# A change to a kernel

A Trainium2 kernel in raw Bass. Each change is traced through the code before it is run; then its result is given, and at the end why.

## The inputs

From the reference program:

~~~python
kernel_name = 'mk_seq_preln_d1_jaxref_r8_9956cf'
_drawn_inputs = setup_inputs
def setup_inputs(seed: int=0):
    np.random.seed(seed)
    _w = jnp.asarray
    def _L0_attn_setup():
        import jax, jax.numpy as jnp
        import numpy as np
        NUM_HEADS = 16
        EPS = 1e-06
        def _split_heads(t, h):
            b, s, d = t.shape
            return t.reshape(b, s, h, d // h).transpose(0, 2, 1, 3)
        key = jax.random.key(seed)
        ks = jax.random.split(key, 6)
        b, s, d = (4, 512, 128)
        scale = 1.0 / np.sqrt(d)
        return {'x': jax.random.normal(ks[0], (b, s, d), dtype=jnp.float32), 'wq': jax.random.normal(ks[1], (d, d), dtype=jnp.float32) * scale, 'wk': jax.random.normal(ks[2], (d, d), dtype=jnp.float32) * scale, 'wv': jax.random.normal(ks[3], (d, d), dtype=jnp.float32) * scale, 'wo': jax.random.normal(ks[4], (d, d), dtype=jnp.float32) * scale, 'bo': jnp.zeros((d,), dtype=jnp.float32)}
    _L0_attn_in = _L0_attn_setup()
    def _L0_ffn_setup():
        import jax, jax.numpy as jnp
        import numpy as np
        D_MODEL = 128
        N_EXPERTS = 16
        TOP_K = 2
        EXPERT_DIM = 128
        SHARED_DIM = 256
        B, T = (2, 128)
        key = jax.random.key(seed)
        ks = jax.random.split(key, 7)
        std = 0.02
        return {'x': jax.random.normal(ks[0], (B, T, D_MODEL), dtype=jnp.float32), 'router_w': jax.random.normal(ks[1], (N_EXPERTS, D_MODEL), dtype=jnp.float32) * std, 'gate_up_w': jax.random.normal(ks[2], (N_EXPERTS, D_MODEL, 2 * EXPERT_DIM), dtype=jnp.float32) * std, 'down_w': jax.random.normal(ks[3], (N_EXPERTS, EXPERT_DIM, D_MODEL), dtype=jnp.float32) * std, 'shared_gate_w': jax.random.normal(ks[4], (SHARED_DIM, D_MODEL), dtype=jnp.float32) * std, 'shared_up_w': jax.random.normal(ks[5], (SHARED_DIM, D_MODEL), dtype=jnp.float32) * std, 'shared_down_w': jax.random.normal(ks[6], (D_MODEL, SHARED_DIM), dtype=jnp.float32) * std}
    _L0_ffn_in = _L0_ffn_setup()
    _d = {'L0_attn_x': _L0_attn_in['x'], 'L0_attn_wq': _L0_attn_in['wq'], 'L0_attn_wk': _L0_attn_in['wk'], 'L0_attn_wv': _L0_attn_in['wv'], 'L0_attn_wo': _L0_attn_in['wo'], 'L0_attn_bo': _L0_attn_in['bo'], 'L0_ffn_router_w': _L0_ffn_in['router_w'], 'L0_ffn_gate_up_w': _L0_ffn_in['gate_up_w'], 'L0_ffn_down_w': _L0_ffn_in['down_w'], 'L0_ffn_shared_gate_w': _L0_ffn_in['shared_gate_w'], 'L0_ffn_shared_up_w': _L0_ffn_in['shared_up_w'], 'L0_ffn_shared_down_w': _L0_ffn_in['shared_down_w']}
    _x0 = _d['L0_attn_x']
    _d['L0_attn_x'] = jax.random.normal(jax.random.fold_in(jax.random.key(seed), 1), (16, 256, 128), dtype=_x0.dtype)
    del _x0
    return _d
def setup_inputs(seed=0):
    import zlib
    import numpy as np
    out = dict(_drawn_inputs(seed))
    spreads = {'L0_attn_bo': (0.0, 0.1)}
    factors = {'L0_attn_wq': 3.425,
     'L0_ffn_router_w': 8.0,
     'L0_ffn_gate_up_w': 8.0,
     'L0_ffn_down_w': 8.0,
     'L0_ffn_shared_gate_w': 6.899,
     'L0_ffn_shared_up_w': 6.837,
     'L0_ffn_shared_down_w': 6.81}
    for name, (base, spread) in spreads.items():
        noise = np.random.default_rng([zlib.crc32(name.encode()), seed]).standard_normal(out[name].shape)
        drawn = base * np.exp(spread * noise) if base else spread * noise
        out[name] = jnp.asarray(drawn.astype(out[name].dtype))
    for name, factor in factors.items():
        out[name] = (out[name] * factor).astype(out[name].dtype)
    return out
~~~

## The kernel

This version passes the check below. Parts that the changes do not touch are left out, as marked.

~~~python
import concourse.bass as bass
from concourse import mybir
from contextlib import ExitStack
P = 128
D = 128
HEADS = 16
HD = D // HEADS
BATCHES, SEQ = 16, 256
TOKENS = BATCHES * SEQ
EXPERTS, TOP_K = 16, 2
EXP_DIM = 128
SHARED = 256
LN_EPS, ATT_EPS = 1e-5, 1e-6
QUAD = 4
QTOK = QUAD * P
NQ = TOKENS // QTOK
# ... lines 17 to 44 stand in the diff
F_SG = EXPERTS * F_EXP
F_SU = F_SG + SHARED
# ... lines 47 to 53 stand in the diff
    x_v = x.rearrange("(q b p j) c -> q p b (j c)", b=SPQ, p=P, j=2)
    out_v = out.rearrange("(q b p j) c -> q p b (j c)", b=SPQ, p=P, j=2)
    with ExitStack() as ctx:
        def sb(name, shape, dt=F32):
            return ctx.enter_context(nc.sbuf_tensor(name, shape, dt))
        def pb(name, shape):
            return ctx.enter_context(nc.psum_tensor(name, shape, F32))
        def sem(name):
            return ctx.enter_context(nc.semaphore(name))
        routed = nc.dram_tensor("routed", ((EXPERTS + 1) * REGION, ROW), F32, kind="Internal").ap()
        results = nc.dram_tensor("results", (PAIRS, D), F32, kind="Internal").ap()
        res_v = results.rearrange("(q b p j k) c -> q p b (j k c)", b=SPQ, p=P, j=2, k=TOP_K)
        X = sb("X", [P, NQ * QTOK])
        X1 = sb("X1", [P, NQ * QTOK])
        ZT = sb("ZT", [P, NQ * QTOK])
        WA = sb("WA", [P, W_ALL])
        WF = sb("WF", [P, F_ALL])
        CN = sb("CN", [P, C_ALL])
        TOK = sb("TOK", [P, NQ * QUAD * TOP_K], U32)
# ... lines 73 to 75 left out
        ones = sb("ones", [P, P], BF16)
        tri = sb("tri", [P, P], BF16)
        eps = sb("eps", [P, 1])
        ident = CN[:, C_IDENT:C_IDENT + P]
# ... lines 80 to 82 left out
        ZB = sb("ZB", [P, NQ * QUAD * TOP_K * ROW])
        Z = ZB[:, :].rearrange("p (q t k r) -> p q t k r", q=NQ, t=QUAD, k=TOP_K)
# ... lines 85 to 88 left out
        rq = sb("rq", [P, QTOK])
        eq = sb("eq", [P, QTOK])
# ... lines 91 to 104 left out
        top_i = sb("top_i", [P, QUAD, 8], U32)
# ... lines 106 to 108 left out
        chosen_all = sb("chosen_all", [P, EXPERTS], BF16)
        slot = sb("slot", [P, QUAD, EXPERTS])
        slot_k = sb("slot_k", [P, QUAD, TOP_K, EXPERTS])
# ... lines 112 to 135 stand in the diff
        pKV = pb("pKV", [P, 2, 256])
        pN = pb("pN", [P, QUAD, 256])
        pZ = pb("pZ", [P, 512])
        pO = pN[:, 0:2, :].rearrange("p a c -> p (a c)")
# ... lines 140 to 155 stand in the diff
        c_ln, c_y, c_n1, c_n2 = sem("c_ln"), sem("c_y"), sem("c_n1"), sem("c_n2")
        a_T, a_xT, a_q, a_kv = sem("a_T"), sem("a_xT"), sem("a_q"), sem("a_kv")
        a_rk, a_ek, a_rq, a_eq, a_v = sem("a_rk"), sem("a_ek"), sem("a_rq"), sem("a_eq"), sem("a_v")
        a_kf, a_qf = sem("a_kf"), sem("a_qf")
        b_kv, b_mask, b_num = sem("b_kv"), sem("b_mask"), sem("b_num")
        b_den, b_rden, b_att = sem("b_den"), sem("b_rden"), sem("b_att")
        b_T, b_aT, b_wo = sem("b_T"), sem("b_aT"), sem("b_wo")
        c_x1, c_stats, c_aggr, c_rstd = sem("c_x1"), sem("c_stats"), sem("c_aggr"), sem("c_rstd")
        c_z, c_zdup, c_T, c_zT = sem("c_z"), sem("c_zdup"), sem("c_T"), sem("c_zT")
        c_lg, c_top, c_idx = sem("c_lg"), sem("c_top"), sem("c_idx")
        c_oh, c_ch, c_rank, c_chq, c_cha = sem("c_oh"), sem("c_ch"), sem("c_rank"), sem("c_chq"), sem("c_cha")
# ... lines 167 to 179 stand in the diff
        def wait(eng, semaphore, count):
            if not isinstance(count, int) or count > 0:
                eng.wait_ge(semaphore, count)
        def quad(t, q):
            return t[:, bass.ds(q * QTOK, QTOK)]
# ... lines 185 to 187 left out
            return q if q < 2 else q // 2 + 1
        def wait_apart(eng, semaphore, count):
            eng.wait_ge(semaphore, count)
# ... lines 191 to 204 stand in the diff
            for q in range(NQ):
                sp.dma_start(quad(X, q).rearrange("p (b f) -> p b f", b=SPQ), x_v[q]).then_inc(s_x[q], 16)
# ... lines 207 to 234 stand in the diff
        def _(pool):
            for q in range(NQ):
                pool.wait_ge(c_rows, q + 1)
                pool.wait_ge(c_pay, q + 1)
                wait_apart(pool, c_zdup, q + 1)
                for t in range(QUAD):
                    for k in range(TOP_K):
# ... lines 242 to 257 stand in the diff
            act.dma_start(WA[:, :], w_att).then_inc(s_wa, 16)
            act.dma_start(TOK[:, :], tokid).then_inc(s_tok, 16)
            def rstd(mv, rs, aggr, ln, y, q, tiles=range(QUAD)):
# ... lines 261 to 264 left out
                nc.scalar.activation(rs[:, 1, t], rs[:, 0, t], ACT.Exp, scale=-0.5).then_inc(y, 1)
            act.preload_act_table_set("natural_log_exp_and_others")
            def norm1(q):
                act.wait_ge(a_shift, unit_of(q) + 1)
                wait(act, a_T, q - 1)
                for t in range(QUAD):
                    i = nc.scalar.activation(XN[:, q % 2, t, :], X[:, bass.ds(q * QTOK + t * D, D)], ACT.Identity,
                                             bias=a_rs[:, 5, bass.ds(q * QUAD + t, 1)],
                                             scale=a_rs[:, 4, bass.ds(q * QUAD + t, 1)])
                i.then_inc(a_norm, 1)
            def tokens_t(q):
                act.wait_ge(a_T, q + 1)
                wait(act, a_q, q - 1)
                nc.scalar.copy(XNT[:, q % 2, :], pT[:, :]).then_inc(a_xT, 1)
            def step(s):
                this, att_, last, coming = has(s, 0), has(s, 1), has(s, 2), has(s, -1)
# ... lines 281 to 284 left out
                if this:
                    act.wait_ge(a_kv, s + 1)
                    nc.scalar.activation(rk[:, :, :], pKVN[:, :, 0:D], ACT.Relu, scale=-1.0).then_inc(a_rk, 1)
                    wait(act, b_kv, s - 1)
                    nc.scalar.copy(V[:, s % 2, :, 0:D], pKVN[:, :, D:2 * D]).then_inc(a_v, 1)
                    act.wait_ge(a_rk, s + 1)
                    wait(act, a_kf, s)
                    nc.scalar.activation(ek[:, :, :], rk[:, :, :], ACT.Exp, scale=-1.0).then_inc(a_ek, 1)
                    act.wait_ge(a_q, s + 1)
                    nc.scalar.activation(rq[:, :], pQ[:, :], ACT.Relu, scale=-1.0).then_inc(a_rq, 1)
                if last:
                    act.wait_ge(c_T, s - 1)
                    nc.scalar.copy(quad(ZT, s - 2), pZ[:, :]).then_inc(c_zT, 1)
                if this:
                    act.wait_ge(a_rq, s + 1)
                    wait(act, a_qf, s)
                    nc.scalar.activation(eq[:, :], rq[:, :], ACT.Exp, scale=-1.0).then_inc(a_eq, 1)
# ... lines 302 to 306 left out
                if att_:
                    q = s - 1
                    act.wait_ge(b_T, q + 1)
                    wait(act, b_wo, q)
                    nc.scalar.copy(attT[:, :], pAT).then_inc(b_aT, 1)
                if last:
                    q = s - 2
# ... lines 314 to 319 stand in the diff
                    tokens_t(s + 1)
            rstd(a_mv, a_rs, a_aggr, a_ln, a_y, 0, unit(0))
            norm1(0)
# ... lines 323 to 360 stand in the diff
                act.wait_ge(c_out, q + 1)
                act.dma_start(out_v[q], quad(X1, q).rearrange("p (b f) -> p b f", b=SPQ)).then_inc(s_out, 16)
            act.wait_ge(s_out, 16 * NQ)
        @block.vector
# ... lines 365 to 376 stand in the diff
                i.then_inc(stats, 1)
            def bn_aggr(stat, mv, stats, aggr, q, tiles=range(QUAD)):
# ... lines 379 to 382 left out
            def newton1(mv, rs, y, n1, q, tiles=range(QUAD)):
                t = slice(tiles.start, tiles.stop)
                dve.wait_ge(y, q + 1)
                nc.vector.scalar_tensor_tensor(rs[:, 2, t], mv[:, t, 1], LN_EPS, rs[:, 1, t], ALU.add, ALU.mult).then_inc(n1, 1)
            def newton2(rs, n1, n2, q, tiles=range(QUAD)):
                t = slice(tiles.start, tiles.stop)
                dve.wait_ge(n1, q + 1)
                nc.vector.scalar_tensor_tensor(rs[:, 3, t], rs[:, 2, t], -0.5, rs[:, 1, t], ALU.mult, ALU.mult).then_inc(n2, 1)
            def newton3(rs, n2, rstd, q, tiles=range(QUAD)):
                t = slice(tiles.start, tiles.stop)
                dve.wait_ge(n2, q + 1)
                nc.vector.scalar_tensor_tensor(rs[:, 4, t], rs[:, 3, t], 1.5, rs[:, 1, t], ALU.add, ALU.mult).then_inc(rstd, 1)
            def shift1(u):
                t = slice(unit(u).start, unit(u).stop)
                dve.wait_ge(a_rstd, u + 1)
                nc.vector.scalar_tensor_tensor(a_rs[:, 5, t], a_mv[:, t, 0], -1.0, a_rs[:, 4, t], ALU.mult, ALU.mult).then_inc(a_shift, 1)
            def residual(q):
                dve.wait_ge(b_wo, q + 1)
                nc.vector.tensor_tensor(quad(X1, q), pO, quad(X, q), ALU.add).then_inc(c_x1, 1)
# ... lines 402 to 407 left out
            def mask(q):
                dve.wait_ge(b_kv, q + 1)
                wait(dve, b_num, q)
# ... lines 411 to 413 left out
                nc.vector.tensor_tensor(
                    KV[:, :, D:RK], pKV[:, :, D:D + 1].to_broadcast([P, SPQ, HEADS]),
                    CN[:, C_MASK + D:C_MASK + RK].unsqueeze(1).to_broadcast([P, SPQ, HEADS]),
                    ALU.mult).then_inc(b_mask, 1)
            def attend1(q):
                dve.wait_ge(b_num, q + 1)
                nc.vector.tensor_scalar(den[:, :, :], pN[:, :, D:RK], ATT_EPS, None, ALU.add).then_inc(b_den, 1)
                dve.wait_ge(b_den, q + 1)
                nc.vector.reciprocal(rden[:, :, :], den[:, :, :]).then_inc(b_rden, 1)
            def attend2(q):
                dve.wait_ge(b_rden, q + 1)
                wait(dve, b_T, q)
                nc.vector.tensor_tensor(
                    att[:, :, :].rearrange("p t (h d) -> p t h d", d=HD),
                    pN[:, :, 0:D].rearrange("p t (h d) -> p t h d", d=HD),
                    rden[:, :, :].unsqueeze(3).to_broadcast([P, QUAD, HEADS, HD]), ALU.mult).then_inc(b_att, 1)
# ... lines 430 to 490 left out
            def step(s):
                this, att_, last, tail = has(s, 0), has(s, 1), has(s, 2), has(s, 3)
# ... lines 493 to 525 left out
                if last:
                    route(s - 2)
            def bias_parts():
                dve.wait_ge(s_bo, 16)
                with nc.allow_low_precision("three bfloat16 parts that add up to the float32 number"):
                    nc.vector.tensor_copy(bo_part[0][:, :], bo_row[:, :]).then_inc(s_parts, 1)
                    dve.wait_ge(s_parts, 1)
                    nc.vector.tensor_tensor(bo_rest[:, 0, :], bo_row[:, :], bo_part[0][:, :], ALU.subtract).then_inc(s_parts, 1)
                    dve.wait_ge(s_parts, 2)
                    nc.vector.tensor_copy(bo_part[1][:, :], bo_rest[:, 0, :]).then_inc(s_parts, 1)
                    dve.wait_ge(s_parts, 3)
                    nc.vector.tensor_tensor(bo_rest[:, 1, :], bo_rest[:, 0, :], bo_part[1][:, :], ALU.subtract).then_inc(s_parts, 1)
                    dve.wait_ge(s_parts, 4)
                    nc.vector.tensor_copy(bo_part[2][:, :], bo_rest[:, 1, :]).then_inc(s_parts, 1)
            statistics(0)
            dve.wait_ge(s_cn, 16)
            nc.vector.tensor_copy(tri[:, :], CN[:, C_TRI:C_TRI + P]).then_inc(s_tri, 1)
            newton(0)
            bias_parts()
            statistics(1)
            newton(1)
            dve.wait_ge(s_tok, 16)
            nc.vector.tensor_copy(Z[:, :, :, :, D].bitcast(U32),
                                  TOK[:, :].rearrange("p (q t k) -> p q t k", q=NQ, t=QUAD))
# ... lines 550 to 564 stand in the diff
                nc.vector.tensor_tensor(sh_h[:, :], pSU[pair], sh_s[:, :], ALU.mult).then_inc(h_h, 1)
            def shared_add(i):
                dve.wait_ge(h_d, i + 1)
# ... lines 568 to 608 stand in the diff
                        shared_h(it + (AHEAD - 1))
                    if j == 9:
# ... lines 611 to 624 stand in the diff
                x1 = quad(X1, q).rearrange("p (t c) -> p t c", t=QUAD)
                nc.vector.tensor_tensor(x1, x1, y_of[:, q, :, 0, :], ALU.add).then_inc(c_sum, 1)
                dve.wait_ge(c_sum, q + 1)
                nc.vector.tensor_tensor(x1, x1, y_of[:, q, :, 1, :], ALU.add).then_inc(c_out, 1)
            def due(k):
                return min(NQ, max(0, 2 * k - 5))
# ... lines 631 to 638 left out
            for q in range(due(HALVES - 1 - AFTER), NQ):
                total(q)
        @block.tensor
        def _(pe):
# ... lines 643 to 646 left out
            pe.wait_ge(s_ones, 1)
# ... lines 648 to 650 left out
            def shared_gu_part(i, part, pair=0):
                f, w0, bank = part // 2, (F_SG, F_SU)[part % 2], (pSG, pSU)[part % 2][pair]
                if part == 0:
                    wait(pe, h_h, i - 1 if isinstance(i, int) else i)
# ... lines 655 to 658 left out
            def shared_d_part(i, t):
                if t == 0:
                    pe.wait_ge(h_h, i + 1)
                    wait(pe, h_add, i)
# ... lines 663 to 674 left out
            def tokens_t(q):
                pe.wait_ge(a_norm, q + 1)
                wait(pe, a_xT, q)
# ... lines 678 to 715 left out
            def logits(q):
                pe.wait_ge(c_zT, q + 1)
                for t in range(QUAD):
                    at = q * QTOK + t * P
# ... lines 720 to 736 left out
            def ranks(q):
                pe.wait_ge(s_tri, 1)
                pe.wait_ge(c_ch, q + 1)
                wait(pe, c_cha, q)
# ... lines 741 to 747 left out
            def step(s):
                this, att_, last, coming = has(s, 0), has(s, 1), has(s, 2), has(s, -1)
                filling, draining = s < 2, s >= NQ
# ... lines 751 to 765 left out
                if s == NQ + 1:
                    pe.wait_ge(c_x1, NQ)
# ... lines 768 to 776 left out
                if att_:
                    if filling:
                        hold(pZ, 3)
                    att_t(s - 1)
                if last:
                    if draining:
                        hold(pT, 3)
# ... lines 784 to 786 left out
                if last:
                    if draining:
                        hold(pT, 6)
                    ranks(s - 2)
            step(-1)
            for s in range(NQ + 2):
                step(s)
# ... lines 794 to 815 stand in the diff
                        shared_gu_part(it + (AHEAD - 1), j - 1)
                    if 7 <= j <= 8:
# ... lines 818 to 842 stand in the diff
                    shared_gu(i + 2)
            pe.wait_ge(t_table, 2)
# ... lines 845 to 859 stand in the diff
            for i in range(AFTER, HALVES):
                shared_d(i)
                if i + 2 < HALVES:
                    shared_gu(i + 2)
def kernel(L0_attn_x, L0_attn_wq, L0_attn_wk, L0_attn_wv, L0_attn_wo, L0_attn_bo, L0_ffn_router_w,
           L0_ffn_gate_up_w, L0_ffn_down_w, L0_ffn_shared_gate_w, L0_ffn_shared_up_w, L0_ffn_shared_down_w):
    import numpy as np
    import concourse.bacc as bacc
    from concourse.bass_utils import run_bass_kernel_spmd
    f32 = np.float32
    t = lambda a: np.asarray(a).T
    w_att = np.ascontiguousarray(np.concatenate(
        [t(L0_attn_wq), t(L0_attn_wk), t(L0_attn_wv), t(L0_attn_wo), t(L0_ffn_router_w)], axis=1))
    experts = np.concatenate([np.asarray(L0_ffn_gate_up_w), np.asarray(L0_ffn_down_w)], axis=2)
    experts = experts.transpose(1, 0, 2).reshape(P, -1)
    s_down = t(L0_ffn_shared_down_w).reshape(SHARED // P, P, D).transpose(1, 0, 2).reshape(P, -1)
    w_ffn = np.ascontiguousarray(np.concatenate(
        [experts, t(L0_ffn_shared_gate_w), t(L0_ffn_shared_up_w), s_down], axis=1))
    i, c = np.arange(P)[:, None], np.arange(P)[None, :]
    e = np.arange(EXPERTS)[None, :]
    consts = np.zeros((P, C_ALL), f32)
    consts[:, C_IDENT:C_IDENT + P] = i == c
    consts[:, C_TRI:C_TRI + P] = i < c
# ... lines 883 to 892 stand in the diff
        "x": np.ascontiguousarray(np.asarray(L0_attn_x).reshape(TOKENS, D)),
        "w_att": w_att,
        "bo": np.ascontiguousarray(np.asarray(L0_attn_bo).reshape(1, D)),
        "w_ffn": w_ffn,
        "consts": consts,
        "tokid": tokid.astype(np.uint32),
# ... lines 899 to 904 left out
    return r.results[0]["out"].reshape(BATCHES, SEQ, D)
~~~

## The check

Each version is built for the chip and then run in the instruction-level simulator with its race detector on. The run must end, and the outputs must be finite and agree with the reference within bounds. A version can fail by a data race, a semaphore race, a deadlock, NaN or inf, wrong values, a read of memory that it has not written, or a refusal by the build. The simulator fills memory that was never written with NaN and refuses most reads of bytes that still belong to an earlier tile.

## Change 1, to the kernel above

~~~diff
--- before.py
+++ after.py
@@ -17,28 +17,31 @@
 SPQ = QTOK // SEQ
 RK = D + HEADS
 REGION = TOKENS + P
-REGION_BLOCKS = REGION // P
 ROW = D + 2
-SKIP = 1 << 20
 PAIRS = TOP_K * TOKENS
-MAX_BLOCKS = PAIRS // P + EXPERTS - 1
+BLOCKS = PAIRS // P
+MAX_ITEMS = BLOCKS + EXPERTS - 1
 BODY = 16
-TURNS = -(-MAX_BLOCKS // BODY)
-BLOCKS = TURNS * BODY
+TURNS = -(-MAX_ITEMS // BODY)
+ITEMS = TURNS * BODY
 HALF = 2 * P
 HALVES = TOKENS // HALF
-AHEAD = 7
+AHEAD = 5
 AFTER = AHEAD + TURNS - 1
-ACT_PADS = 6
-LEAD = 4
+LEAD = 5
 PARTS = 3
-PAD_PARTS = 16
+PAD_ROWS = 8
+YROW = D + 2
+T_ROW, T_EXP, T_Y = 0, 1, 2
 C_IDENT, C_TRI, C_MASK = 0, P, 2 * P
 C_IOTA = C_MASK + RK
 C_BASE = C_IOTA + EXPERTS
 C_SLOT = C_BASE + EXPERTS
 C_CUM = C_SLOT + 1
-C_ALL = C_CUM + 2 * EXPERTS
+C_STRICT = C_CUM + EXPERTS
+C_ONE = C_STRICT + EXPERTS
+C_BLOCK = C_ONE + EXPERTS
+C_ALL = C_BLOCK + BLOCKS
 W_Q, W_KV, W_O, W_R = 0, D, 3 * D, 4 * D
 W_ALL = 4 * D + EXPERTS
 F_EXP = 2 * EXP_DIM + D
@@ -47,7 +50,7 @@
 F_SD = F_SU + SHARED
 F_ALL = F_SD + SHARED // P * D
 def preln_block(nc, x, w_att, bo, w_ffn, consts, tokid, out):
-    assert BODY % 2 == 0 and AHEAD % 2 == 1 and P == D == EXP_DIM
+    assert BODY % 2 == 0 and AHEAD % 2 == 1 and P == D == EXP_DIM and BLOCKS % PAD_ROWS == 0
     F32, BF16 = mybir.dt.float32, mybir.dt.bfloat16
     U32, I32 = mybir.dt.uint32, mybir.dt.int32
     ALU, ACT, AX = mybir.AluOpType, mybir.ActivationFunctionType, mybir.AxisListType
@@ -112,24 +115,28 @@
         ROWS = sb("ROWS", [P, NQ, QUAD, TOP_K], U32)
         gate_e = sb("gate_e", [P, QUAD, TOP_K])
         gate_1 = sb("gate_1", [P, QUAD, TOP_K])
-        pad = sb("pad", [PAD_PARTS, P // PAD_PARTS, ROW])
+        pad = sb("pad", [P, PAD_ROWS, ROW])
         pad_at = sb("pad_at", [1, EXPERTS], I32)
-        nb_a = sb("nb_a", [EXPERTS, P], I32)
-        nb_b = sb("nb_b", [EXPERTS, P], I32)
-        nb = sb("nb", [EXPERTS, P])
+        cnt_e = sb("cnt_e", [EXPERTS, P])
+        ends_a = sb("ends_a", [EXPERTS, 2, P], I32)
+        ends_b = sb("ends_b", [EXPERTS, 2, P], I32)
+        top_b = sb("top_b", [EXPERTS, P])
+        split = sb("split", [EXPERTS, P])
         before = sb("before", [P, EXPERTS])
-        before_nb = sb("before_nb", [P, EXPERTS])
-        blk = sb("blk", [P, 3])
-        table_f = sb("table_f", [P, 2])
-        table_b = sb("table_b", [1, LEAD + P], I32)
-        table_e = sb("table_e", [1, LEAD + P], I32)
+        before_v = sb("before_v", [P, 2, EXPERTS])
+        item = sb("item", [P, 3])
+        item_b = sb("item_b", [P, 1])
+        item_r = sb("item_r", [P, 2])
+        within = sb("within", [P, BLOCKS], BF16)
+        table_f = sb("table_f", [P, 3])
+        table = sb("table", [1, 3, LEAD + P], I32)
+        done = sb("done", [1, BLOCKS], I32)
         XS = sb("XS", [P, BODY, ROW])
-        Y = sb("Y", [P, BODY, D])
+        Y = sb("Y", [P, (BLOCKS + 1) * YROW])
         xhT = sb("xhT", [P, 2, 2, P])
         sg = sb("sg", [P, 2, EXP_DIM])
         h = sb("h", [P, 2, EXP_DIM])
-        sh_s = sb("sh_s", [P, 2 * HALF])
-        sh_h = sb("sh_h", [P, 2 * HALF])
+        sh_s, sh_h = rq, eq
         pT = pb("pT", [P, 512])
         pQ = pb("pQ", [P, 512])
         pKVN = pb("pKVN", [P, QUAD, 256])
@@ -140,16 +147,16 @@
         pAT = pKV[:, :, :].rearrange("p a c -> p (a c)")
         pL = pZ[:, 0:QUAD * EXPERTS].rearrange("p (t e) -> p t e", e=EXPERTS)
         pR = pZ[:, 128:128 + QUAD * EXPERTS].rearrange("p (t e) -> p t e", e=EXPERTS)
-        pXH = pT[:, 0:2 * P].rearrange("p (a c) -> p a c", a=2)
+        pXH = pT[:, :].rearrange("p (b a c) -> p b a c", b=2, a=2)
         pGU = [pQ, pZ]
-        pY = pKVN[:, 0, 0:D]
+        pY = [pKVN[:, 0, 0:D], pKVN[:, 1, 0:D]]
         pSG = [pKVN[:, 2:4, :].rearrange("p a c -> p (a c)"), pQ]
         pSU = [pN[:, 0:2, :].rearrange("p a c -> p (a c)"), pN[:, 2:4, :].rearrange("p a c -> p (a c)")]
         pSD = pAT[:, 0:2 * D]
         s_cn, s_tok, s_wa, s_wf = sem("s_cn"), sem("s_tok"), sem("s_wa"), sem("s_wf")
         waited = sem("waited")
         s_x = [sem(f"s_x{q}") for q in range(NQ)]
-        s_ones, s_pad, s_tri, s_bo, s_parts = sem("s_ones"), sem("s_pad"), sem("s_tri"), sem("s_bo"), sem("s_parts")
+        s_ones, s_tri, s_bo, s_parts = sem("s_ones"), sem("s_tri"), sem("s_bo"), sem("s_parts")
         a_stats, a_aggr, a_rstd, a_norm = sem("a_stats"), sem("a_aggr"), sem("a_rstd"), sem("a_norm")
         a_ln, a_y, a_n1, a_n2 = sem("a_ln"), sem("a_y"), sem("a_n1"), sem("a_n2")
         a_shift = sem("a_shift")
@@ -167,13 +174,14 @@
         c_slot, c_slotk, c_rows = sem("c_slot"), sem("c_slotk"), sem("c_rows")
         c_ge, c_g1, c_pay = sem("c_ge"), sem("c_g1"), sem("c_pay")
         scat = [sem("scat0"), sem("scat1")]
-        t_cnt, t_nba, t_nbb, t_nb, t_cum = sem("t_cnt"), sem("t_nba"), sem("t_nbb"), sem("t_nb"), sem("t_cum")
-        t_v, t_tab, t_row, t_table, t_pad, t_pads = (sem("t_v"), sem("t_tab"), sem("t_row"),
-                                                     sem("t_table"), sem("t_pad"), sem("t_pads"))
+        t_cnt, t_cnts, t_end, t_int, t_shift, t_split = (sem("t_cnt"), sem("t_cnts"), sem("t_end"), sem("t_int"),
+                                                         sem("t_shift"), sem("t_split"))
+        t_cum, t_v, t_tab, t_row, t_table = sem("t_cum"), sem("t_v"), sem("t_tab"), sem("t_row"), sem("t_table")
+        t_pad, t_still, t_pads, t_zero = sem("t_pad"), sem("t_still"), sem("t_pads"), sem("t_zero")
         xs = [sem(f"xs{j}") for j in range(BODY)]
-        ysc = [sem(f"ysc{j}") for j in range(BODY // 2)]
+        ysc = [sem(f"ysc{j}") for j in range(4)]
         s_T, s_xhT, s_gu, s_silu, s_h = sem("s_T"), sem("s_xhT"), sem("s_gu"), sem("s_silu"), sem("s_h")
-        s_D, s_y = sem("s_D"), sem("s_y")
+        s_D, s_acc = sem("s_D"), sem("s_acc")
         h_gu, h_silu, h_h, h_d, h_add = sem("h_gu"), sem("h_silu"), sem("h_h"), sem("h_d"), sem("h_add")
         yl = [sem(f"yl{q}") for q in range(NQ)]
         c_sum, c_out, s_out = sem("c_sum"), sem("c_out"), sem("s_out")
@@ -191,14 +199,10 @@
             eng.sem_inc(waited, 1)
         def has(s, lag):
             return 0 <= s - lag < NQ
-        def values(eng, row, start, count, most):
+        def values(eng, row, most):
             return nc.values_load_multi_w_load_instructions(
-                row[0:1, bass.ds(start, count)], engines=(eng.engine,), min_val=0, max_val=most,
+                row, engines=(eng.engine,), min_val=0, max_val=most,
                 skip_runtime_bounds_check_because="the table is clamped where it is made")[1]
-        def pads(eng, first, count):
-            for at in values(eng, pad_at, first, count, EXPERTS * REGION - P):
-                eng.dma_start(routed[bass.ds(at, P), :].rearrange("(p r) c -> p r c", p=PAD_PARTS),
-                              pad[:, :, :]).then_inc(t_pads, 16)
         block = ctx.enter_context(nc.Block())
         @block.sync
         def _(sp):
@@ -207,28 +211,35 @@
                 if q == 0:
                     sp.dma_start(bo_row[:, :], bo).then_inc(s_bo, 16)
             sp.dma_start(WF[:, :], w_ffn).then_inc(s_wf, 16)
-            sp.wait_ge(s_pad, 1)
-            sp.dma_start(routed[EXPERTS * REGION:EXPERTS * REGION + P, :].rearrange("(p r) c -> p r c", p=PAD_PARTS),
-                         pad[:, :, :]).then_inc(t_pads, 16)
+            sp.wait_ge(t_pad, 1)
+            for g in range(EXPERTS + 1):
+                sp.dma_start(routed[g * REGION:g * REGION + P, :].rearrange("(p r) c -> p r c", r=PAD_ROWS),
+                             pad[0:P // PAD_ROWS, :, :]).then_inc(t_still, 16)
+            sp.dma_start(Y[:, 0:BLOCKS * YROW].rearrange("p (a f) -> p a f", f=PAD_ROWS * ROW),
+                         pad[:, :, :].rearrange("p r c -> p (r c)").unsqueeze(1)
+                         .to_broadcast([P, BLOCKS // PAD_ROWS, PAD_ROWS * ROW])).then_inc(t_zero, 16)
+            sp.dma_start(Y[:, BLOCKS * YROW:], pad[:, 0, :]).then_inc(t_zero, 16)
+            sp.wait_ge(t_still, 16 * (EXPERTS + 1))
             sp.wait_ge(t_pad, 2)
-            pads(sp, 0, EXPERTS - ACT_PADS)
-            def places(it):
-                return values(sp, table_b, it * BODY + LEAD, BODY, EXPERTS * REGION_BLOCKS)
-            def load(it, at):
+            for at in values(sp, pad_at[0:1, :], EXPERTS * REGION):
+                sp.dma_start(routed[bass.ds(at, P), :], pad[:, 0, :]).then_inc(t_pads, 16)
+            def rows(it):
+                return values(sp, table[0:1, T_ROW, bass.ds(it * BODY + LEAD, BODY)], EXPERTS * REGION)
+            def load(it, at, first):
                 for j in range(BODY):
-                    if j % 2 == 0:
-                        wait(sp, ysc[j // 2], it * 32)
-                    sp.dma_start(XS[:, j, :], routed[bass.ds(at[j] * P, P), :]).then_inc(xs[j], 16)
+                    if j % 2 == 0 and not first:
+                        sp.wait_ge(s_acc, it * BODY + (j + 2 - BODY))
+                    sp.dma_start(XS[:, j, :], routed[bass.ds(at[j], P), :]).then_inc(xs[j], 16)
             sp.wait_ge(t_table, 2)
-            at = places(0)
-            sp.wait_ge(t_pads, 16 * (EXPERTS + 1))
+            at = rows(0)
+            sp.wait_ge(t_pads, 16 * EXPERTS)
             for s_ in scat:
                 sp.wait_ge(s_, 16 * QUAD * TOP_K * NQ // 2)
-            load(0, at)
+            load(0, at, True)
             with sp.Fori(1, TURNS) as it:
-                load(it, places(it))
+                load(it, rows(it), False)
             for s_ in ysc:
-                sp.wait_ge(s_, 32 * TURNS)
+                sp.wait_ge(s_, 16 * BLOCKS // 4)
             for q in range(NQ):
                 sp.dma_start(YL[:, q, :].rearrange("p (b f) -> p b f", b=SPQ), res_v[q]).then_inc(yl[q], 16)
         @block.gpsimd
@@ -242,16 +253,16 @@
                         nc.gpsimd.indirect_dma_start(
                             routed, bass.IndirectOffsetOnAxis(ap=ROWS[:, q, t, k:k + 1], axis=0),
                             Z[:, q, t, k, :], None).then_inc(scat[q % 2], 16)
-            def scatter(it, apart):
-                for j in range(BODY):
-                    if j % apart == 0:
-                        wait_apart(pool, s_y, it * BODY + (j + apart))
-                    nc.gpsimd.indirect_dma_start(
-                        results, bass.IndirectOffsetOnAxis(ap=XS[:, j, D:D + 1].bitcast(U32), axis=0),
-                        Y[:, j, :], None, bounds_check=PAIRS - 1, oob_is_err=False).then_inc(ysc[j // 2], 16)
-            scatter(0, 1)
-            with pool.Fori(1, TURNS) as it:
-                scatter(it, 2)
+            last = [b for b in range(BLOCKS) if b < 4 or (b < 16 and b % 2 == 1) or b % 4 == 3]
+            pool.wait_ge(t_table, 2)
+            need = [pool.value_load(done[0:1, b:b + 1], min_val=1, max_val=ITEMS) for b in last]
+            for b in range(BLOCKS):
+                if b == 0 or b - 1 in last:
+                    at = next(i for i in range(len(last)) if last[i] >= b)
+                    wait_apart(pool, s_acc, need[at])
+                nc.gpsimd.indirect_dma_start(
+                    results, bass.IndirectOffsetOnAxis(ap=Y[:, b * YROW + D:b * YROW + D + 1].bitcast(U32), axis=0),
+                    Y[:, b * YROW:b * YROW + D], None).then_inc(ysc[b % 4], 16)
         @block.scalar
         def _(act):
             act.dma_start(CN[:, :], consts).then_inc(s_cn, 16)
@@ -314,6 +325,8 @@
                     act.wait_ge(c_top, q + 1)
                     wait(act, c_g1, q)
                     nc.scalar.activation(gate_e[:, :, :], top[:, :, 0:TOP_K], ACT.Exp, scale=-1.0).then_inc(c_ge, 1)
+                    if q == NQ - 1:
+                        act.preload_act_table_set("silu_and_others")
                     act.wait_ge(c_z, q + 1)
                     nc.scalar.copy(Z[:, q, :, 1, 0:D], Z[:, q, :, 0, 0:D]).then_inc(c_zdup, 1)
                 if coming:
@@ -323,38 +336,37 @@
             rstd(a_mv, a_rs, a_aggr, a_ln, a_y, 1, unit(1))
             for s in range(-1, NQ + 2):
                 step(s)
+            def item_t(n, j, rows=True, hid=True):
+                a, b = (0 if rows else 1), (2 if hid else 1)
+                act.wait_ge(s_T, n + 1)
+                wait(act, s_D, n - 4)
+                wait(act, s_gu, n - 1)
+                nc.scalar.copy(xhT[:, j % 2, a:b, :], pXH[:, j % 2, a:b, :]).then_inc(s_xhT, 1)
             def silu(n, j):
                 act.wait_ge(s_gu, n + 1)
                 wait(act, s_h, n - 1)
                 nc.scalar.activation(sg[:, j % 2, :], pGU[j % 2][:, 0:EXP_DIM], ACT.Silu).then_inc(s_silu, 1)
-            def scaled(n, j):
-                act.wait_ge(s_D, n + 1)
-                nc.scalar.activation(Y[:, j, :], pY, ACT.Copy, scale=XS[:, j, D + 1:D + 2]).then_inc(s_y, 1)
             def shared(i, pair=0):
                 act.wait_ge(h_gu, i + 1)
                 wait(act, h_h, i)
                 nc.scalar.activation(sh_s[:, :], pSG[pair][:, :], ACT.Silu).then_inc(h_silu, 1)
-            shared(0)
-            act.wait_ge(t_pad, 2)
-            for i in range(1, AHEAD):
-                if i <= ACT_PADS // 2:
-                    pads(act, EXPERTS - ACT_PADS + 2 * (i - 1), 2)
+            for i in range(AHEAD):
                 shared(i, i % 2)
             def body(it, first):
                 for j in range(BODY):
                     n = it * BODY + j
                     if not first and j == 5:
                         shared(it + (AHEAD - 1))
+                    item_t(n, j, hid=not (first and j < 3))
                     if not (first and j < 1):
                         silu(n - 1, (j - 1) % BODY)
-                    if not (first and j < 4):
-                        scaled(n - 4, (j - 4) % BODY)
             body(0, True)
             with act.Fori(1, TURNS) as it:
                 body(it, False)
-            silu(BLOCKS - 1, BODY - 1)
-            for k in range(4, 0, -1):
-                scaled(BLOCKS - k, BODY - k)
+            for k in range(3):
+                item_t(ITEMS + k, k, rows=False)
+                if k == 0:
+                    silu(ITEMS - 1, BODY - 1)
             for i in range(AFTER, HALVES):
                 shared(i, i % 2)
             for q in range(NQ):
@@ -365,12 +377,10 @@
         def _(dve):
             nc.vector.memset(ones[:, :], 1.0)
             nc.vector.memset(chosen_all[:, :], 0.0)
-            nc.vector.memset(table_e[0:1, 0:LEAD], 0).then_inc(t_table, 1)
+            nc.vector.memset(table[0:1, :, 0:LEAD], 0).then_inc(t_table, 1)
             nc.vector.memset(eps[:, :], LN_EPS)
             nc.vector.memset(pad[:, :, :], 0.0).then_inc(t_pad, 1)
             nc.vector.memset(V[:, :, :, D:D + 1], 1.0).then_inc(s_ones, 1)
-            dve.wait_ge(t_pad, 1)
-            nc.vector.memset(pad[:, :, D:D + 1].bitcast(U32), SKIP).then_inc(s_pad, 1)
             def bn_stats(src, at, stat, stats, tiles=range(QUAD)):
                 for t in tiles:
                     i = nc.vector.bn_stats(stat[:, t, :], src[:, bass.ds(at + t * D, D)])
@@ -550,15 +560,19 @@
             statistics(2)
             for s in range(NQ + 3):
                 step(s)
-            def transposed(n, j, rows=True, hid=True):
-                a, b = (0 if rows else 1), (2 if hid else 1)
-                dve.wait_ge(s_T, n + 1)
-                wait(dve, s_D, n - 4)
-                nc.vector.tensor_copy(xhT[:, j % 2, a:b, :], pXH[:, a:b, :]).then_inc(s_xhT, 1)
             def hidden(n, j):
                 dve.wait_ge(s_silu, n + 1)
+                wait(dve, s_T, n + 2)
                 nc.vector.tensor_tensor(h[:, j % 2, :], pGU[j % 2][:, EXP_DIM:2 * EXP_DIM], sg[:, j % 2, :],
                                         ALU.mult).then_inc(s_h, 1)
+            def gather(n, j, y):
+                dve.wait_ge(s_D, n + 1)
+                wait(dve, s_acc, n)
+                index = Y[:, D:].bitcast(U32)[:, bass.ds(y, 1)]
+                nc.vector.tensor_tensor(index, XS[:, j, D:D + 1].bitcast(U32), index, ALU.add)
+                part = Y[:, bass.ds(y, D)]
+                nc.vector.scalar_tensor_tensor(part, pY[j % 2], XS[:, j, D + 1:D + 2], part,
+                                               ALU.mult, ALU.add).then_inc(s_acc, 1)
             def shared_h(i, pair=0):
                 dve.wait_ge(h_silu, i + 1)
                 wait(dve, h_d, i)
@@ -568,41 +582,51 @@
                 x1 = X1[:, bass.ds(i * HALF, HALF)]
                 nc.vector.tensor_tensor(x1, pSD, x1, ALU.add).then_inc(h_add, 1)
             dve.wait_ge(t_cnt, 1)
-            cnt = pZ[0:EXPERTS, 0:P]
-            nc.vector.tensor_scalar(nb_a[:, :], cnt, float(P - 1), None, ALU.add).then_inc(t_nba, 1)
+            nc.vector.tensor_copy(cnt_e[:, :], pZ[0:EXPERTS, 0:P]).then_inc(t_cnts, 1)
             nc.vector.tensor_tensor(pad_at[0:1, :], pZ[0:1, 256:256 + EXPERTS], CN[0:1, C_BASE:C_BASE + EXPERTS],
                                     ALU.add).then_inc(t_pad, 1)
-            dve.wait_ge(t_nba, 1)
-            nc.vector.tensor_single_scalar(nb_b[:, :], nb_a[:, :], 7, ALU.arith_shift_right).then_inc(t_nbb, 1)
-            dve.wait_ge(t_nbb, 1)
-            nc.vector.tensor_copy(nb[:, :], nb_b[:, :]).then_inc(t_nb, 1)
+            dve.wait_ge(t_end, 1)
+            end = pZ[0:EXPERTS, P:2 * P]
+            nc.vector.tensor_scalar(ends_a[:, 0, :], end, float(P - 1), None, ALU.add)
+            nc.vector.tensor_copy(ends_a[:, 1, :], end).then_inc(t_int, 1)
+            dve.wait_ge(t_int, 1)
+            nc.vector.tensor_single_scalar(ends_b[:, :, :], ends_a[:, :, :], 7, ALU.arith_shift_right).then_inc(t_shift, 1)
+            dve.wait_ge(t_shift, 1)
+            nc.vector.tensor_copy(top_b[:, :], ends_b[:, 0, :])
+            nc.vector.tensor_tensor(split[:, :], ends_b[:, 0, :], ends_b[:, 1, :], ALU.subtract).then_inc(t_split, 1)
             shared_h(0)
             dve.wait_ge(t_cum, 1)
-            cum = pZ[:, 0:EXPERTS]
-            nbs = pZ[:, EXPERTS:2 * EXPERTS]
             slot_id = CN[:, C_SLOT:C_SLOT + 1]
-            nc.vector.tensor_scalar(before[:, :], cum, slot_id, None, ALU.is_le).then_inc(t_v, 1)
+            nc.vector.tensor_scalar(before[:, :], pZ[:, 0:EXPERTS], slot_id, None, ALU.is_le).then_inc(t_v, 1)
             dve.wait_ge(t_v, 1)
-            nc.vector.tensor_tensor(before_nb[:, :], before[:, :], nbs, ALU.mult).then_inc(t_v, 1)
-            nc.vector.tensor_reduce(blk[:, 0:1], before[:, :], AX.X, ALU.add).then_inc(t_v, 1)
+            nc.vector.tensor_tensor(before_v[:, :, :], before[:, :].unsqueeze(1).to_broadcast([P, 2, EXPERTS]),
+                                    pZ[:, EXPERTS:3 * EXPERTS].rearrange("p (a e) -> p a e", a=2), ALU.mult).then_inc(t_v, 1)
+            nc.vector.tensor_reduce(item[:, 0:1], before[:, :], AX.X, ALU.add).then_inc(t_v, 1)
             dve.wait_ge(t_v, 3)
-            nc.vector.tensor_reduce(blk[:, 1:2], before_nb[:, :], AX.X, ALU.add).then_inc(t_v, 1)
-            nc.vector.tensor_scalar(blk[:, 2:3], blk[:, 0:1], float(REGION_BLOCKS), slot_id, ALU.mult, ALU.add).then_inc(t_v, 1)
-            nc.vector.tensor_scalar(table_f[:, 1:2], blk[:, 0:1], float(EXPERTS - 1), float(F_EXP), ALU.min, ALU.mult)
-            dve.wait_ge(t_v, 5)
-            nc.vector.tensor_scalar(table_f[:, 0:1], blk[:, 2:3], blk[:, 1:2], float(EXPERTS * REGION_BLOCKS),
-                                    ALU.subtract, ALU.min).then_inc(t_tab, 1)
+            nc.vector.tensor_reduce(item[:, 1:3], before_v[:, :, :], AX.X, ALU.add).then_inc(t_v, 1)
+            nc.vector.tensor_scalar(table_f[:, T_EXP:T_EXP + 1], item[:, 0:1], float(EXPERTS - 1), float(F_EXP), ALU.min, ALU.mult)
+            dve.wait_ge(t_v, 4)
+            nc.vector.tensor_scalar(item_b[:, :], item[:, 1:2], -1.0, slot_id, ALU.mult, ALU.add).then_inc(t_v, 1)
+            nc.vector.tensor_scalar(item_r[:, 0:1], item[:, 0:1], float(REGION), item[:, 2:3], ALU.mult, ALU.subtract).then_inc(t_v, 1)
+            dve.wait_ge(t_v, 6)
+            nc.vector.scalar_tensor_tensor(item_r[:, 1:2], item_b[:, :], float(P), item_r[:, 0:1], ALU.mult, ALU.add).then_inc(t_v, 1)
+            nc.vector.tensor_scalar(table_f[:, T_Y:T_Y + 1], item_b[:, :], float(BLOCKS), float(YROW), ALU.min, ALU.mult)
+            nc.vector.tensor_scalar(within[:, :], CN[:, C_BLOCK:C_BLOCK + BLOCKS], item_b[:, :], None, ALU.is_ge)
+            dve.wait_ge(t_v, 7)
+            nc.vector.tensor_scalar(table_f[:, T_ROW:T_ROW + 1], item_r[:, 1:2], float(P), float(EXPERTS * REGION),
+                                    ALU.add, ALU.min).then_inc(t_tab, 1)
             shared_h(1, 1)
             shared_add(0)
             dve.wait_ge(t_row, 1)
-            nc.vector.tensor_copy(table_b[0:1, LEAD:], pZ[0:1, P:2 * P])
-            nc.vector.tensor_copy(table_e[0:1, LEAD:], pZ[0:1, 2 * P:3 * P]).then_inc(t_table, 1)
+            nc.vector.tensor_copy(done[0:1, :], pZ[0:1, 64:64 + BLOCKS])
+            nc.vector.tensor_copy(table[0:1, :, LEAD:], pZ[0:1, P:4 * P].rearrange("p (a c) -> p a c", a=3)).then_inc(t_table, 1)
             for i in range(1, AHEAD):
                 if i + 1 < AHEAD:
                     shared_h(i + 1, (i + 1) % 2)
-                if i + 1 < AHEAD:
                     shared_add(i)
+            dve.wait_ge(t_zero, 32)
             def body(it, first):
+                y = values(dve, table[0:1, T_Y, bass.ds(it * BODY, BODY)], BLOCKS * YROW)
                 for j in range(BODY):
                     n = it * BODY + j
                     if not first and j == 6:
@@ -611,14 +635,16 @@
                         shared_add(it + (AHEAD - 1))
                     if not (first and j < 2):
                         hidden(n - 2, (j - 2) % BODY)
-                    transposed(n, j, hid=not (first and j < 3))
+                    if not (first and j < LEAD):
+                        gather(n - LEAD, (j - LEAD) % BODY, y[j])
             body(0, True)
             with dve.Fori(1, TURNS) as it:
                 body(it, False)
-            for k in range(3):
+            y = values(dve, table[0:1, T_Y, ITEMS:ITEMS + LEAD], BLOCKS * YROW)
+            for k in range(LEAD):
                 if k < 2:
-                    hidden(BLOCKS - 2 + k, BODY - 2 + k)
-                transposed(BLOCKS + k, k, rows=False)
+                    hidden(ITEMS - 2 + k, BODY - 2 + k)
+                gather(ITEMS - LEAD + k, BODY - LEAD + k, y[k])
             def total(q):
                 dve.wait_ge(yl[q], 16)
                 dve.wait_ge(h_add, 2 * q + 2)
@@ -794,22 +820,27 @@
             def transposes(n, it, j, rows=True, hid=True):
                 if rows:
                     pe.wait_ge(xs[j], it * 16 + 16)
-                wait(pe, s_xhT, n)
+                wait(pe, s_xhT, n - 1)
                 if rows:
-                    i = nc.tensor.transpose(pXH[:, 0, :], XS[:, j, 0:D], ident)
+                    i = nc.tensor.transpose(pXH[:, j % 2, 0, :], XS[:, j, 0:D], ident)
                 if hid:
                     pe.wait_ge(s_h, n - 2)
-                    i = nc.tensor.transpose(pXH[:, 1, :], h[:, (j - 3) % 2, :], ident)
+                    i = nc.tensor.transpose(pXH[:, j % 2, 1, :], h[:, (j - 3) % 2, :], ident)
                 i.then_inc(s_T, 1)
             def gate_up(n, j, w):
+                pe.wait_ge(s_xhT, n + 1)
+                wait(pe, s_h, n - 1)
                 nc.tensor.matmul(pGU[j % 2][:, 0:2 * EXP_DIM], xhT[:, j % 2, 0, :],
                                  WF[:, bass.ds(w, 2 * EXP_DIM)], start=True, stop=True).then_inc(s_gu, 1)
             def down(n, j, w):
-                wait(pe, s_y, n)
-                nc.tensor.matmul(pY, xhT[:, (j + 3) % 2, 1, :], WF[:, 2 * EXP_DIM:][:, bass.ds(w, D)],
+                pe.wait_ge(s_xhT, n + 4)
+                wait(pe, s_acc, n - 1)
+                nc.tensor.matmul(pY[j % 2], xhT[:, (j + 3) % 2, 1, :], WF[:, 2 * EXP_DIM:][:, bass.ds(w, D)],
                                  start=True, stop=True).then_inc(s_D, 1)
+            def experts(it, start, count):
+                return values(pe, table[0:1, T_EXP, bass.ds(it * BODY + start, count)], (EXPERTS - 1) * F_EXP)
             def body(it, first):
-                w = values(pe, table_e, it * BODY, BODY + LEAD, (EXPERTS - 1) * F_EXP)
+                w = experts(it, 1, BODY + 3)
                 for j in range(BODY):
                     n = it * BODY + j
                     if not first and 1 <= j <= 4:
@@ -818,25 +849,31 @@
                         shared_d_part(it + (AHEAD - 1), j - 7)
                     transposes(n, it, j, hid=not (first and j < 3))
                     if not (first and j < 1):
-                        gate_up(n - 1, (j - 1) % BODY, w[j - 1 + LEAD])
+                        gate_up(n - 1, (j - 1) % BODY, w[j + 3])
                     if not (first and j < 4):
-                        down(n - 4, (j - 4) % BODY, w[j - 4 + LEAD])
+                        down(n - 4, (j - 4) % BODY, w[j])
             pe.wait_ge(c_cha, NQ)
             pe.wait_ge(c_slot, NQ)
             nc.tensor.matmul(pZ[0:EXPERTS, 0:P], chosen_all[:, :], ones[:, :], start=True, stop=True)
             nc.tensor.matmul(pZ[0:1, 256:256 + EXPERTS], ones[:, 0:1], chosen_all[:, :], start=True, stop=True).then_inc(t_cnt, 1)
+            pe.wait_ge(t_cnts, 1)
+            nc.tensor.matmul(pZ[0:EXPERTS, P:2 * P], CN[0:EXPERTS, C_CUM:C_CUM + EXPERTS], cnt_e[:, :],
+                             start=True, stop=True).then_inc(t_end, 1)
             pe.wait_ge(c_zT, NQ)
             shared_gu(1)
-            pe.wait_ge(t_nb, 1)
+            pe.wait_ge(t_split, 1)
             pe.wait_ge(t_pad, 2)
-            nc.tensor.matmul(pZ[:, 0:2 * EXPERTS], nb[:, :], CN[0:EXPERTS, C_CUM:C_CUM + 2 * EXPERTS],
+            nc.tensor.matmul(pZ[:, 0:2 * EXPERTS], split[:, :], CN[0:EXPERTS, C_STRICT:C_STRICT + 2 * EXPERTS],
+                             start=True, stop=False)
+            nc.tensor.matmul(pZ[:, 0:EXPERTS], top_b[:, :], CN[0:EXPERTS, C_ONE:C_ONE + EXPERTS], start=False, stop=True)
+            nc.tensor.matmul(pZ[:, 2 * EXPERTS:3 * EXPERTS], cnt_e[:, :], CN[0:EXPERTS, C_ONE:C_ONE + EXPERTS],
                              start=True, stop=True).then_inc(t_cum, 1)
             shared_d(0)
             shared_gu(2)
             pe.wait_ge(t_tab, 1)
-            for a in range(2):
-                i = nc.tensor.matmul(pZ[0:1, 128 + a * P:128 + (a + 1) * P], table_f[:, a:a + 1], ident, start=True, stop=True)
-            i.then_inc(t_row, 1)
+            for a in (T_ROW, T_EXP, T_Y):
+                nc.tensor.matmul(pZ[0:1, (a + 1) * P:(a + 2) * P], table_f[:, a:a + 1], ident, start=True, stop=True)
+            nc.tensor.matmul(pZ[0:1, 64:64 + BLOCKS], ones[:, 0:1], within[:, :], start=True, stop=True).then_inc(t_row, 1)
             for i in range(1, AHEAD - 1):
                 shared_d(i)
                 if i + 2 < AHEAD:
@@ -845,15 +882,13 @@
             body(0, True)
             with pe.Fori(1, TURNS) as it:
                 body(it, False)
-            w = values(pe, table_e, BLOCKS, LEAD, (EXPERTS - 1) * F_EXP)
+            w = experts(TURNS, 1, 4)
             for k in range(4):
                 if k < 3:
-                    transposes(BLOCKS + k, 0, k, rows=False)
-                else:
-                    pe.wait_ge(s_xhT, BLOCKS + k)
+                    transposes(ITEMS + k, 0, k, rows=False)
                 if k == 0:
-                    gate_up(BLOCKS - 1, BODY - 1, w[LEAD - 1])
-                down(BLOCKS - 4 + k, BODY - 4 + k, w[LEAD - 4 + k])
+                    gate_up(ITEMS - 1, BODY - 1, w[3])
+                down(ITEMS - 4 + k, BODY - 4 + k, w[k])
             pe.wait_ge(h_h, AFTER)
             shared_gu(AFTER)
             shared_gu(AFTER + 1)
@@ -883,10 +918,12 @@
     consts[:, C_MASK:C_MASK + D] = i // HD == c // HD
     consts[:, C_MASK + D:C_MASK + RK] = i // HD == e
     consts[:, C_IOTA:C_IOTA + EXPERTS] = e
-    consts[:, C_BASE:C_BASE + EXPERTS] = e * REGION
+    consts[:, C_BASE:C_BASE + EXPERTS] = P + e * REGION
     consts[:, C_SLOT:C_SLOT + 1] = i
     consts[0:EXPERTS, C_CUM:C_CUM + EXPERTS] = i[:EXPERTS] <= e
-    consts[0:EXPERTS, C_CUM + EXPERTS:C_ALL] = i[:EXPERTS] == e
+    consts[0:EXPERTS, C_STRICT:C_STRICT + EXPERTS] = i[:EXPERTS] < e
+    consts[0:EXPERTS, C_ONE:C_ONE + EXPERTS] = i[:EXPERTS] == e
+    consts[:, C_BLOCK:C_BLOCK + BLOCKS] = np.arange(BLOCKS)[None, :]
     q, b, j, k = np.meshgrid(np.arange(NQ), np.arange(SPQ), np.arange(2), np.arange(TOP_K), indexing="ij")
     tokid = ((q * QTOK + b * SEQ + j) * TOP_K + k).reshape(1, -1) + 2 * TOP_K * i
     arrays = {
~~~

### Trace

1. The diff, hunk by hunk.
- Constants: regions gain a front pad. Work goes from blocks per expert to items, with BLOCKS=64, MAX_ITEMS=79, TURNS=5, ITEMS=80, AHEAD=5, LEAD=5, YROW=130.
- Buffers: `pad` is [128,8,130], `Y` holds 65 blocks of 130, `table` is [1,3,133], `done` is new, and `sh_s, sh_h = rq, eq`.
- PSUM: `pXH` is doubled inside pT, and `pY` is doubled inside the first bank of pKVN.
- Semaphores: `t_*` is reworked, `ysc` has 4 members, and `s_acc` replaces `s_y`.
- SP: front pads, zeroing of Y, tail pads, loads by row.
- Pool: 64 unrolled scatters, gated by `need`.
- ACT: a silu preload, and `item_t` takes over the transposed copies.
- DVE: table arithmetic, and `gather` accumulates into Y.
- PE: count, end and cumulative matmuls, new waits and new table columns.
- Host: C_BASE is shifted by P, plus STRICT, ONE and BLOCK constants.

2. Is the item table right? Let C_e be the inclusive cumulative count. `ends_b` holds ceil(C/128) and floor(C/128), and `split` is their difference. The matmul with C_STRICT gives the sum of split over e'<e. The `start=False` matmul adds top_b on columns 0:16, whose bits the first matmul set. The result is ceil(C_e)+sum of earlier splits, the number of items through e. The total is at most 64+15=79, which fits 80.

3. Block and row. `before` counts finished experts, giving e. `item[:,1]` sums their splits, so block = slot − that. First item of e: slot = ceil(C_{e-1})+earlier splits, block = floor(C_{e-1}). Correct. Row = e·4224 + 128 + 128·block − S_e. As 128·block−S_e > −128, it begins at or after the region start. Rows before the expert's data are the front pad; rows after it are the tail pad at `P + e*REGION + cnt`, 128 rows long. A slot past the total has e=16, S=8192, block≥64, so its row clamps to 16·4224=67584, which the g=16 front pad writes. T_Y clamps to 64·130=8320, the spare block of Y. All of these integers are exact in float32.

4. `t_v` counts: 1, then 2 and 3, wait 3, then 4, wait 4, then 5 and 6, wait 6, then 7, wait 7. Each reader of `item`, `item_b` or `item_r` stands behind the matching wait. T_EXP, T_Y and `within` are written earlier on DVE's FIFO than the instruction carrying `t_tab`. Closed.

5. Table columns. An entry for item n sits at n+5. PE takes `experts(it, 1, 19)`: gate_up(n−1) needs column n+4, `w[j+3]`; down(n−4) needs n+1, `w[j]`; the largest index is 18. Gather(n−5) needs column n, `y[j]`. Tail: gate_up(79) is column 84=`w[3]`, downs 76..79 are 81..84, and gathers 75..79 are 80..84. All are below 133.

6. Pads and first writes. `t_pad` 1 guards reads of `pad`. Front pads finish (`16*(EXPERTS+1)`) before tail pads, so a tail pad running into the next front pad is ordered. The Y copies write 8·1040=8320 and then 130 columns, the whole 8450. DVE waits for `t_zero` 32, both full increments.

7. XS reuse. Load of slot j in turn it waits for s_acc ≥ 16(it−1)+j+2, covering even j and j+1. For it=1, j=14 that is 16. Gather 15 runs at DVE step 20, which needs loads only up to about slot 4. No cycle there. PE uses XS before s_D, which gather awaits.

8. Pipeline waits.
- `item_t(n)` waits s_D n−4, covering down(n−5), the last reader of that hidden half, and s_gu n−1, covering gate_up(n−2).
- `gate_up(n)` waits s_h n−1, so pGU[n%2] has been read.
- `down(n)` waits s_xhT n+4 and s_acc n−1, so gather(n−2) is done.
- `hidden(n)` waits s_T n+2, so transposes(n+1) has read h of item n−2.
- `silu(n)` waits s_h n−1 for sg.

9. Deadlock by hand at step n=20. transposes(20) needs s_h 18, hidden(17), DVE step 19. That needs s_T 19 and silu(17), both earlier. gate_up(19) needs item_t(19), which needs s_T 20, s_D 15 and s_gu 18. down(16) needs s_acc 15, gather(14), DVE step 19, which needs s_D 15, PE step 18. All point backwards. Tail: hidden(79) needs s_T 81, which transposes(80) gives, and down(79) needs s_xhT 83, the count after the third tail copy. Closed.

10. Gather. The index add has one SBUF pair in U32, values below 8192, zeros elsewhere. The scaled add has one PSUM tensor, an XS pointer scalar and Y, legal for VectorE. `wait(dve, s_acc, n)` orders the read of Y after the previous gather. The index write precedes, on the same FIFO, the instruction that increments s_acc.

11. Scatter. `done[b]` counts items with block ≤ b, monotone in b. `last` ends at 63, and each group waits for the need of its last block. Each ysc member gets 16 scatters, 256, equal to `16 * BLOCKS // 4`. Every pair has one row in Y, so `results` is fully written.

12. Shared work. rq and eq hold 512 columns, equal to 2·HALF. In-loop halves are 5..8, AFTER=9, and half 4 is added at j==9 of turn 0. The silu preload follows the last printed Exp. PE's tail has s_h ≥ 80 before pQ is reused by half 9.

13. Banks. transposes(n) waits only for s_xhT n−1, so PE may write one half of pT while ACT copies the other. Likewise down(n) with s_acc n−1 may write one half of the pKVN bank while gather(n−1) reads the other. The `t_end` matmul waits for `t_cnts` only, while `pad_at` may still be reading pZ columns 256..271. The Trainium skill's PSUM page calls two engines on one bank and quadrant at once a collision even at disjoint columns. Bytes never overlap: pT halves are 0:256 and 256:512, pY is 0:128 and 256:384, and pZ has 128:256 against 256:272. Whether the simulator's detector reports at bank grain is not settled by the printed lines. This stays open.

14. Space: Y grows by 25608 bytes per partition, sh_s and sh_h return 4096. The total cannot be formed, since several buffers are left out.

15. Weighing. The arithmetic, column offsets, counts and byte-level orders all close. The open danger is bank sharing between PE and ACT or DVE, which would be B if checked per bank. The riskiest new access by bytes is the read-modify-write of Y, closed by `wait(dve, s_acc, n)` and `wait_apart(pool, s_acc, need[at])`. A pass is the likelier outcome, with a bank conflict the main alternative.

Verdict before the run: it passes the check (chance of passing: 66 in 100).

### Result

The version failed with a data race.

~~~text
PsumBankConflict: PSUM bank conflict (core 0): PE WRITE(pZ) and the earlier DVE READ(pZ) both use PSUM bank 7, partitions 0-31, and nothing orders them: the earlier instruction is DVE instruction #419 and engine PE is only synchronized with DVE instructions through #418.
Prior Instruction I-2493 : DVE TensorTensor out=[dt.int32@pad_at_set:[[16, 1], [1, 16]]] in=[dt.float32@pZ_set+256:[[512, 1], [1, 16]], dt.float32@CN_set+416:[[545, 1], [1, 16]]] op=AluOpType.add  update:S[t_pad]++1
Current Instruction I-3954 :  PE Matmult wait:S[t_cnts]>=1 out=[dt.float32@pZ_set+128:[[512, 16], [1, 128]]] in=[dt.float32@cnt_e_set:[[128, 16], [1, 128]], dt.float32@CN_set+433:[[545, 16], [1, 16]]] start_tensor_calc=True stop_tensor_calc=True tile_size=(32, 32) tile_position=(0, 0)  update:S[t_end]++1
  F
~~~

## Trying a fix

Step 13 found it: the `t_end` matmul (I-3954) awaits only `t_cnts`, so bank 7 may still be read for `pad_at` (I-2493, DVE #419). PE must await `t_pad` 2. Its pT and `pY` sharing needs `s_xhT` n and `s_acc` n; `item_t(82)` awaits impossible `s_gu` 81.

~~~diff
--- before.py
+++ after.py
@@ -341,5 +341,6 @@
                 act.wait_ge(s_T, n + 1)
                 wait(act, s_D, n - 4)
-                wait(act, s_gu, n - 1)
+                if rows:
+                    wait(act, s_gu, n - 1)
                 nc.scalar.copy(xhT[:, j % 2, a:b, :], pXH[:, j % 2, a:b, :]).then_inc(s_xhT, 1)
             def silu(n, j):
@@ -821,5 +822,5 @@
                 if rows:
                     pe.wait_ge(xs[j], it * 16 + 16)
-                wait(pe, s_xhT, n - 1)
+                wait(pe, s_xhT, n)
                 if rows:
                     i = nc.tensor.transpose(pXH[:, j % 2, 0, :], XS[:, j, 0:D], ident)
@@ -835,5 +836,5 @@
             def down(n, j, w):
                 pe.wait_ge(s_xhT, n + 4)
-                wait(pe, s_acc, n - 1)
+                wait(pe, s_acc, n)
                 nc.tensor.matmul(pY[j % 2], xhT[:, (j + 3) % 2, 1, :], WF[:, 2 * EXP_DIM:][:, bass.ds(w, D)],
                                  start=True, stop=True).then_inc(s_D, 1)
@@ -858,4 +859,5 @@
             nc.tensor.matmul(pZ[0:1, 256:256 + EXPERTS], ones[:, 0:1], chosen_all[:, :], start=True, stop=True).then_inc(t_cnt, 1)
             pe.wait_ge(t_cnts, 1)
+            pe.wait_ge(t_pad, 2)
             nc.tensor.matmul(pZ[0:EXPERTS, P:2 * P], CN[0:EXPERTS, C_CUM:C_CUM + EXPERTS], cnt_e[:, :],
                              start=True, stop=True).then_inc(t_end, 1)
~~~

DVE raises `t_pad` to 2 before needing `t_end`. `item_t(n-1)` and `gather(n-1)` now finish before PE writes their banks again; both depend only on earlier PE work, so no cycle appears. Tail copies leave the row half of `xhT` alone, so dropping their `s_gu` wait is safe, and `s_gu` ends at 80. Left-out lines, or an order on the reused `rq` and `eq`, may still hide a fault; a pass is likelier. Chance of passing: 77 in 100.

The patched version passed the check.

The pass shows all pairs that the check tests ordered; the patched version was not run on a chip. The `t_pad` wait cures the fault, though the quote "PE must await `t_pad` 2" is too strong: raising `t_cnts` after both reads would do. The `s_xhT` and `s_acc` waits give up the overlap that the doubled `pXH` and `pY` offered. No run tested those waits, or the tail guard, alone.

## Why change 1 failed

The rule is that two engines need ordering per PSUM bank and 32-partition quadrant, not per byte; it comes from the Trainium skill's PSUM page. Before the change, PE's next printed write of this bank stood behind both of its waits; the change put a write behind `t_cnts` alone, which the first of the two reads raises. A chip can be harmed: the page measured TensorE writes against VectorE reads at disjoint columns raising `PSUM_COLLISION` and corrupting reads when they overlap.

The trace in hindsight. Step 13 found the exact pair and cited the collision rule, then left it open as a doubt about the detector; the first run settles the grain. Step 15 weighted byte order above it and forecast a pass.

Step 8 closed `down(n)` because gather(n−2) was done. That orders bytes only: gather(n−1) may still read the other half of the bank. Step 13 named this too, and transposes(n) against ACT's copy within pT. The first run reports neither; the patched version orders both.

Step 9 called the tail closed without counting `s_gu`. The printed `gate_up` calls cover items 0 to 79, so they raise it to 80, while the third tail copy waited for 81. On the printed lines that is a deadlock, which the first run did not report. The patched version skips this wait where no row half is copied.

To carry over. When a change adds an access to a PSUM bank or double-buffers inside one, check that the waits before it cover every earlier access by another engine anywhere in that bank and quadrant, including an instruction just after the one that increments the awaited semaphore. Disjoint columns do not close the question. In a pipeline's tail, compare each awaited count with the total number of increments.
